# A change to a kernel

A Trainium2 kernel in Tile for eight cores. Each change is traced through the code before it is run; then its result is given, and at the end why.

## The inputs

From the reference program:

~~~python
kernel_name = 'mk_cond_resid_d2_seqx_r4_fb6a28'
~~~

The reference program's inputs, by name, type and shape, before any split over the cores:

~~~text
x: bfloat16 [4, 512, 256]
cond_1024: bfloat16 [4, 256]
L0_cond_w_q: bfloat16 [256, 256]
L0_cond_b_q: bfloat16 [256]
L0_cond_w_k: bfloat16 [256, 256]
L0_cond_b_k: bfloat16 [256]
L0_cond_w_v: bfloat16 [256, 256]
L0_cond_b_v: bfloat16 [256]
L0_cond_w_o: bfloat16 [256, 256]
L0_cond_b_o: bfloat16 [256]
L0_cond_w_f1: bfloat16 [256, 1024]
L0_cond_b_f1: bfloat16 [1024]
L0_cond_w_f2: bfloat16 [1024, 256]
L0_cond_b_f2: bfloat16 [256]
L0_cond_w_ada: bfloat16 [256, 1536]
L0_cond_b_ada: bfloat16 [1536]
L1_cond_Wx: bfloat16 [256, 1024]
L1_cond_Wh: bfloat16 [256, 1024]
L1_cond_b: bfloat16 [1024]
~~~

## The kernel

This version passes the check below.

~~~python
import math
import concourse.bass as bass
from concourse import mybir
AF = mybir.ActivationFunctionType
ALU = mybir.AluOpType
AX = mybir.AxisListType
F32 = mybir.dt.float32
BF = mybir.dt.bfloat16
N_ITER = 10
LAG = 3
NCH = 4
def _beta(a, b):
    return math.exp(math.lgamma(a) + math.lgamma(b) - math.lgamma(a + b))
RATIO = _beta(8.0, 0.5) / _beta(128.0, 0.5)
EPS = 1e-7
MAXT = 1.0 - 1e-05
CLIP = 0.5 * math.log((1.0 + MAXT) / (1.0 - MAXT))
def input_shard_spec():
    b = ("core_a", "core_b")
    return {"x": (b, None, None), "cond_1024": (b, None)}
def kernel(tc, ins, outs):
    nc = tc.nc
    V, A, P, G = nc.vector, nc.scalar, nc.tensor, nc.gpsimd
    out = outs[0]
    pid = nc.partition_id()
    par = nc.s_assert_within(pid % 2, 0, 1) if hasattr(nc, "s_assert_within") else pid % 2
    import contextlib
    es = contextlib.ExitStack()
    es2 = contextlib.ExitStack()
    sb = es.enter_context(tc.sbuf_pool(name="sb", bufs=1))
    def T(shape, dt, name):
        return sb.tile(shape, dt, name=name)
    nc.scalar.preload_act_table_set("natural_log_exp_and_others")
    xb = T([128, 4, 256], BF, "xb")
    x_own = ins["x"][0, bass.ds(par * 256, 256), :].rearrange("(j p) d -> p j d", p=128)
    x_oth = ins["x"][0, bass.ds((1 - par) * 256, 256), :].rearrange("(j p) d -> p j d", p=128)
    condT = T([128, 2], BF, "condT")
    w_ada = T([128, 2, 1536], BF, "w_ada")
    b_ada = T([1, 1536], BF, "b_ada")
    wqkv = T([128, 2, 768], BF, "wqkv")
    bqkv = T([1, 768], BF, "bqkv")
    wo = T([128, 2, 256], BF, "wo")
    bo = T([1, 256], BF, "bo")
    wf1 = T([128, 2, 1024], BF, "wf1")
    bf1 = T([1, 1024], BF, "bf1")
    wf2 = T([128, 8, 256], BF, "wf2")
    bf2 = T([1, 256], BF, "bf2")
    wx = T([128, 2, 1024], BF, "wx")
    bx = T([1, 1024], BF, "bx")
    wh = T([128, 2, 1024], BF, "wh")
    def kview(name):
        return ins[name].rearrange("(k p) n -> p k n", p=128)
    def row(name):
        return ins[name].rearrange("(o n) -> o n", o=1)
    nc.sync.dma_start(out=xb[:, 0:2, :], in_=x_own)
    nc.scalar.dma_start(out=xb[:, 2:4, :], in_=x_oth)
    with nc.allow_non_contiguous_dma(reason="small transposed vector"):
        nc.scalar.dma_start(out=condT[:], in_=ins["cond_1024"].rearrange("o (k p) -> p (o k)", p=128))
    nc.scalar.dma_start(out=b_ada[:], in_=row("L0_cond_b_ada"))
    nc.sync.dma_start(out=w_ada[:, :, 0:512], in_=kview("L0_cond_w_ada")[:, :, 0:512])
    for n, nm in enumerate(["q", "k", "v"]):
        nc.sync.dma_start(out=wqkv[:, :, n * 256:(n + 1) * 256], in_=kview("L0_cond_w_" + nm))
    for n, nm in enumerate(["q", "k", "v"]):
        nc.sync.dma_start(out=bqkv[:, n * 256:(n + 1) * 256], in_=row("L0_cond_b_" + nm))
    nc.sync.dma_start(out=w_ada[:, :, 512:1536], in_=kview("L0_cond_w_ada")[:, :, 512:1536])
    for dst, nm in ((bo, "L0_cond_b_o"), (bf2, "L0_cond_b_f2"), (bf1, "L0_cond_b_f1"), (bx, "L1_cond_b")):
        nc.sync.dma_start(out=dst[:], in_=row(nm))
    for dst, nm in ((wo, "L0_cond_w_o"), (wf1, "L0_cond_w_f1"), (wf2, "L0_cond_w_f2"), (wx, "L1_cond_Wx"), (wh, "L1_cond_Wh")):
        nc.sync.dma_start(out=dst[:], in_=kview(nm))
    ident = T([128, 128], BF, "ident")
    ones = T([128, 256], BF, "ones")
    tiny = T([128, 1], F32, "tiny")
    lfloor = T([128, 1], F32, "lfloor")
    V.memset(ones[:], 1.0)
    G.memset(tiny[:], EPS * EPS)
    G.memset(lfloor[:], 2.0 * math.log(EPS))
    G.memset(ident[:], 1.0)
    G.affine_select(out=ident[:], in_=ident[:], pattern=[[1, 128]], base=0, channel_multiplier=-1,
                    compare_op=ALU.is_equal, fill=0.0)
    pads = [T([128, 16, 32], BF, f"pad{i}") for i in range(6)]
    vaug = [T([128, 16, 17], BF, f"vaug{t}") for t in range(4)]
    for i in (0, 2, 1, 3, 4, 5):
        G.memset(pads[i][:], 0.0)
    for i in range(2, 6):
        G.memset(pads[i][:, :, 16:17], 1.0)
    for t in range(4):
        G.memset(vaug[t][:, :, 16:17], 1.0)
    cnt = [0]
    ET = mybir.EngineType
    def small(n, nm="s"):
        cnt[0] += 1
        return T([128, n], F32, f"{nm}{cnt[0]}")
    def act(o, i, f, **kw):
        return A.activation(o, i, f, **kw)
    def inv_norm(S, n, scale):
        r = small(n, "iv")
        act(r[:], S, AF.Ln, bias=tiny[:], scale=scale)
        act(r[:], r[:], AF.Exp, scale=-0.5)
        return r
    def clip_scale(S, n):
        r = inv_norm(S, n, 1.0 / (CLIP * CLIP))
        V.tensor_scalar(out=r[:], in0=r[:], scalar1=1.0, scalar2=None, op0=ALU.min)
        return r
    junk = T([128, 2048], BF, "junk")
    jk = [0]
    def sumsq(src, dst, w=256):
        o = 256 * (jk[0] % 8)
        jk[0] += 1
        act(junk[:, o:o + w], src, AF.Square, accum_out=dst)
    def log_layernorm_y(Sx, mean, var, n):
        L, nn, l1, l2 = small(n, "L"), small(n, "n"), small(n, "la"), small(n, "lb")
        act(L[:], Sx, AF.Ln, bias=tiny[:])
        yield
        act(nn[:], L[:], AF.Exp, scale=0.5)
        yield
        V.tensor_scalar(out=nn[:], in0=nn[:], scalar1=EPS, scalar2=MAXT, op0=ALU.max, op1=ALU.min)
        yield
        act(l1[:], nn[:], AF.Ln, bias=1.0)
        yield
        act(l2[:], nn[:], AF.Ln, bias=1.0, scale=-1.0)
        yield
        V.tensor_tensor(out=l1[:], in0=l1[:], in1=l2[:], op=ALU.subtract)
        yield
        V.reciprocal(l1[:], l1[:])
        yield
        w, rs = small(n, "w"), small(n, "rs")
        V.scalar_tensor_tensor(out=w[:], in0=l1[:], scalar=4e-6, in1=l1[:], op0=ALU.mult, op1=ALU.mult)
        yield
        V.scalar_tensor_tensor(out=w[:], in0=Sx, scalar=EPS * EPS, in1=w[:], op0=ALU.max, op1=ALU.mult)
        yield
        V.tensor_tensor(out=w[:], in0=w[:], in1=var, op=ALU.add)
        yield
        act(w[:], w[:], AF.Ln)
        yield
        act(rs[:], w[:], AF.Exp, scale=-0.5)
        yield
        return rs
    def run(gen):
        while True:
            try:
                next(gen)
            except StopIteration as e:
                return e.value
    def log_layernorm(*a):
        return run(log_layernorm_y(*a))
    x1f = [T([128, 256], F32, f"x1f{t}") for t in range(2)]
    x1T = [T([128, 2, 128], BF, f"x1T{t}") for t in range(2)]
    Sx = T([128, 4], F32, "Sx")
    adaB = [T([128, 2, 256], BF, f"ada{n}") for n in range(3)]
    condB = T([128, 2, 128], BF, "condB")
    boB, bf2B = T([128, 256], BF, "boB"), T([128, 256], BF, "bf2B")
    xg0 = [T([128, 256], F32, f"xg0{t}") for t in range(2)]
    with tc.psum_pool(name="pa", bufs=1) as pa:
        def ada(n):
            ps = pa.tile([128, 2, 256], F32, name="ada_ps", tag="qk", bufs=4)
            pf = ps[:].rearrange("p a b -> p (a b)")
            for k in range(2):
                P.matmul(pf, condB[:, k, :], w_ada[:, k, n * 512:(n + 1) * 512], start=(k == 0), stop=False)
            P.matmul(pf, ones[0:1, 0:128], b_ada[0:1, n * 512:(n + 1) * 512], start=False, stop=True)
            for j in range(2):
                A.add(adaB[n][:, j, :], ps[:, j, :], 1.0) if (n, j) in ((0, 1), (2, 0)) else A.copy(adaB[n][:, j, :], ps[:, j, :])
        mv = T([128, 4, 2], F32, "mv0")
        V.tensor_copy(condB[:], condT[:].unsqueeze(2).to_broadcast([128, 2, 128]))
        for t in range(4):
            sumsq(xb[:, t, :], Sx[:, t:t + 1])
        for t in range(4):
            st = small(6, "bn")
            V.bn_stats(out=st[:], in_=xb[:, t, :])
            V.bn_aggr(out=mv[:, t, :], in_=st[:])
        rs = log_layernorm(Sx[:], mv[:, :, 0], mv[:, :, 1], 4)
        ada(0)
        u = [T([128, 256], BF, f"u{t}") for t in range(4)]
        xm = [T([128, 256], BF, f"xm{t}") for t in range(4)]
        xmT = [T([128, 2, 128], BF, f"xmT{t}") for t in range(4)]
        kT = T([128, 4, 4, 128], BF, "kT")
        qT = T([128, 2, 4, 128], BF, "qT")
        Su = [small(2, "Su") for _ in range(2)]
        for t in range(4):
            V.scalar_tensor_tensor(out=u[t][:], in0=xb[:, t, :], scalar=mv[:, t, 0:1], in1=adaB[0][:, 1, :],
                                   op0=ALU.subtract, op1=ALU.mult)
        for t in range(4):
            V.scalar_tensor_tensor(out=u[t][:], in0=u[t][:], scalar=rs[:, t:t + 1], in1=adaB[0][:, 0, :],
                                   op0=ALU.mult, op1=ALU.add)
            sumsq(u[t][:], Su[t // 2][:, t % 2:t % 2 + 1])
            if t % 2:
                cs = clip_scale(Su[t // 2][:], 2)
                for j in (t - 1, t):
                    V.tensor_scalar(out=xm[j][:], in0=u[j][:], scalar1=cs[:, j % 2:j % 2 + 1], scalar2=None, op0=ALU.mult)
        qks = []
        for t in range(4):
            lo = 0 if t < 2 else 256
            qk = pa.tile([128, 512], F32, name="qk_ps", tag="qk", bufs=4)
            qks.append(qk)
            P.matmul(qk[:, lo:512], ones[0:1, 0:128], bqkv[0:1, lo:512], start=True, stop=False)
            pt = pa.tile([128, 2, 128], BF, name="xT_ps", tag="tp", bufs=2)
            for k in range(2):
                P.transpose(pt[:, k, :], xm[t][:, k * 128:(k + 1) * 128], ident[:])
            A.copy(xmT[t][:], pt[:])
            for k in range(2):
                P.matmul(qk[:, lo:512], xmT[t][:, k, :], wqkv[:, k, lo:512], start=False, stop=(k == 1))
        def head_factors(srcs, w, name):
            nh = w // 16
            N = nh * len(srcs)
            g = N // 16
            sh = small(N + g, "sh")
            for j, src in enumerate(srcs):
                sq = sb.tile([128, 512], F32, name="sq", tag="sq", bufs=3)
                act(sq[:, 0:w], src, AF.Square)
                V.tensor_reduce(out=sh[:, j * nh:(j + 1) * nh], in_=sq[:, 0:w].rearrange("p (h d) -> p h d", d=16), axis=AX.X, op=ALU.add)
            V.tensor_reduce(out=sh[:, N:N + g], in_=sh[:, 0:N].rearrange("p (g h) -> p g h", h=16), axis=AX.X, op=ALU.add)
            r = inv_norm(sh[:], N + g, 1.0 / (CLIP * CLIP))
            V.tensor_scalar(out=r[:, N:N + g], in0=r[:, N:N + g], scalar1=1.0, scalar2=RATIO, op0=ALU.min, op1=ALU.mult)
            fh = small(N, "fh")
            V.tensor_tensor(out=fh[:].rearrange("p (g h) -> p g h", h=16), in0=r[:, 0:N].rearrange("p (g h) -> p g h", h=16),
                            in1=r[:, N:N + g].unsqueeze(2).to_broadcast([128, g, 16]), op=ALU.min)
            return fh
        def scaled(dst, src, f):
            V.tensor_tensor(out=dst, in0=src.rearrange("p (h d) -> p h d", d=16), in1=f.unsqueeze(2).to_broadcast([128, 16, 16]), op=ALU.mult)
        def pad_T(pad, dst):
            pt = pa.tile([128, 4, 128], BF, name="qT_ps", tag="tp", bufs=2)
            for g in range(4):
                P.transpose(pt[:, g, :], pad[:, g * 4:(g + 1) * 4, :].rearrange("p h d -> p (h d)"), ident[:])
            A.copy(dst, pt[:])
        for t in range(2):
            f = head_factors([qks[t][:]], 512, "qk")
            scaled(pads[t][:, :, 0:16], qks[t][:, 0:256], f[:, 0:16])
            scaled(pads[2 + t][:, :, 0:16], qks[t][:, 256:512], f[:, 16:32])
            pad_T(pads[t], qT[:, t])
            pad_T(pads[2 + t], kT[:, :, t, :])
        f = head_factors([qks[2][:, 256:512], qks[3][:, 256:512]], 256, "k")
        for t in (2, 3):
            scaled(pads[2 + t][:, :, 0:16], qks[t][:, 256:512], f[:, (t - 2) * 16:(t - 1) * 16])
            pad_T(pads[2 + t], kT[:, :, t, :])
        for pr in range(2):
            vp = pa.tile([128, 2, 256], F32, name="v_ps", tag="v", bufs=2)
            for j in range(2):
                P.matmul(vp[:, j, :], ones[0:1, 0:128], bqkv[0:1, 512:768], start=True, stop=False)
                for k in range(2):
                    P.matmul(vp[:, j, :], xmT[2 * pr + j][:, k, :], wqkv[:, k, 512:768], start=False, stop=(k == 1))
            fv = head_factors([vp[:].rearrange("p a b -> p (a b)")], 512, "v")
            for j in range(2):
                scaled(vaug[2 * pr + j][:, :, 0:16], vp[:, j, :], fv[:, 16 * j:16 * j + 16])
        ada(1)
        ada(2)
        ps = pa.tile([128, 2, 256], F32, name="ada_ps", tag="qk", bufs=4)
        for j, (brow, dst) in enumerate(((bo, boB), (bf2, bf2B))):
            P.matmul(ps[:, j, :], ones[0:1, 0:128], brow[:], start=True, stop=True)
            A.copy(dst[:], ps[:, j, :])
        for t in range(2):
            G.tensor_tensor(out=xg0[t][:], in0=xb[:, t, :], in1=adaB[1][:, 0, :], op=ALU.mult)
    qTa = [[T([128, 128], BF, f"qTa{t}{g}") for g in range(4)] for t in range(2)]
    osb = [T([128, 16, 17], F32, f"osb{t}") for t in range(2)]
    def mobius(t, lin, pre, biasB, gB, xgv, xbase, S_base, dst, add=None):
        ol, go, xa = [T([128, 256], F32, f"{nm}{cnt[0]}_{t}") for nm in ("ol", "go", "xal")]
        jk2 = T([128, 256], F32, f"jk2_{cnt[0]}_{t}")
        S, xg, om, Sh = small(2, "S"), small(1, "xg"), small(1, "om"), small(1, "Sh")
        V.tensor_scalar(out=om[:], in0=S_base, scalar1=-1.0, scalar2=1.0, op0=ALU.mult, op1=ALU.add)
        yield
        V.scalar_tensor_tensor(out=ol[:], in0=lin, scalar=pre, in1=biasB, op0=ALU.mult, op1=ALU.add)
        yield
        sumsq(ol[:], S[:, 0:1])
        yield
        V.tensor_tensor(out=go[:], in0=ol[:], in1=gB, op=ALU.mult)
        yield
        sumsq(go[:], S[:, 1:2])
        yield
        V.scalar_tensor_tensor(out=jk2[:], in0=ol[:], scalar=1.0, in1=xgv, op0=ALU.mult, op1=ALU.mult, accum_out=xg[:])
        yield
        L, d, n2, W = small(2, "L"), small(1, "d"), small(1, "n2"), small(1, "W")
        act(L[:], S[:], AF.Ln, bias=tiny[:])
        yield
        V.tensor_scalar(out=d[:], in0=L[:, 0:1], scalar1=-2.0 * math.log(CLIP), scalar2=0.0, op0=ALU.add, op1=ALU.max)
        yield
        V.scalar_tensor_tensor(out=n2[:], in0=L[:, 1:2], scalar=d[:], in1=lfloor[:], op0=ALU.subtract, op1=ALU.max)
        yield
        V.tensor_tensor(out=d[:], in0=d[:], in1=n2[:], op=ALU.add)
        yield
        na, e, th, ty, rc = small(1, "na"), small(1, "e"), small(1, "th"), small(1, "ty"), small(1, "rc")
        act(na[:], n2[:], AF.Exp, scale=0.5)
        yield
        act(e[:], na[:], AF.Exp, scale=-2.0)
        yield
        act(W[:], d[:], AF.Exp, scale=-0.5)
        yield
        V.tensor_scalar(out=rc[:], in0=e[:], scalar1=1.0, scalar2=None, op0=ALU.add)
        yield
        V.tensor_scalar(out=th[:], in0=e[:], scalar1=-1.0, scalar2=1.0, op0=ALU.mult, op1=ALU.add)
        yield
        V.reciprocal(rc[:], rc[:])
        yield
        V.tensor_tensor(out=th[:], in0=th[:], in1=rc[:], op=ALU.mult)
        yield
        A1, y2h, den = small(1, "A1"), small(1, "y2h"), small(1, "den")
        V.tensor_tensor(out=ty[:], in0=th[:], in1=W[:], op=ALU.mult)
        yield
        V.scalar_tensor_tensor(out=y2h[:], in0=th[:], scalar=0.5, in1=th[:], op0=ALU.mult, op1=ALU.mult)
        yield
        V.tensor_scalar(out=A1[:], in0=xg[:], scalar1=ty[:], scalar2=0.5, op0=ALU.mult, op1=ALU.add)
        yield
        V.scalar_tensor_tensor(out=den[:], in0=y2h[:], scalar=S_base, in1=A1[:], op0=ALU.mult, op1=ALU.add)
        yield
        V.tensor_scalar(out=den[:], in0=den[:], scalar1=0.5 * EPS, scalar2=None, op0=ALU.max)
        yield
        V.reciprocal(den[:], den[:])
        yield
        al, be = small(1, "al"), small(1, "be")
        V.scalar_tensor_tensor(out=al[:], in0=A1[:], scalar=y2h[:], in1=den[:], op0=ALU.add, op1=ALU.mult)
        yield
        V.scalar_tensor_tensor(out=be[:], in0=ty[:], scalar=om[:], in1=den[:], op0=ALU.mult, op1=ALU.mult)
        yield
        V.tensor_scalar(out=be[:], in0=be[:], scalar1=0.5, scalar2=None, op0=ALU.mult)
        yield
        if add is None:
            act(xa[:], xbase, AF.Identity, scale=al[:])
            yield
        else:
            V.scalar_tensor_tensor(out=xa[:], in0=xbase, scalar=al[:], in1=add, op0=ALU.mult, op1=ALU.add)
            yield
        V.scalar_tensor_tensor(out=dst, in0=go[:], scalar=be[:], in1=xa[:], op0=ALU.mult, op1=ALU.add)
        yield
    def transposed(pool, src, dst, eng=None):
        pt = pool.tile([128, 2, 128], BF, name="t_ps", tag="tp", bufs=1)
        for k in range(2):
            P.transpose(pt[:, k, :], src[:, k * 128:(k + 1) * 128], ident[:])
        (eng or A.copy)(dst[:], pt[:])
    def clip_scale_y(S, n):
        r = inv_norm(S, n, 1.0 / (CLIP * CLIP))
        yield
        V.tensor_scalar(out=r[:], in0=r[:], scalar1=1.0, scalar2=None, op0=ALU.min)
        yield
        return r
    def post(t, pool, mtag, nb):
        def mt(shape, nm):
            return pool.tile(shape, F32, name=nm, tag=mtag, bufs=nb)
        o = osb[t]
        ro, ro2, red, F = small(16, "ro"), small(16, "ro2"), small(16, "red"), small(16, "F")
        sqo = T([128, 16, 16], F32, f"sqo{t}")
        V.reciprocal(ro[:], o[:, :, 16])
        yield
        act(sqo[:], o[:, :, 0:16], AF.Square)
        yield
        V.tensor_tensor(out=ro2[:], in0=ro[:], in1=ro[:], op=ALU.mult)
        yield
        V.tensor_reduce(out=red[:], in_=sqo[:], axis=AX.X, op=ALU.add)
        yield
        V.tensor_tensor(out=ro2[:], in0=red[:], in1=ro2[:], op=ALU.mult)
        yield
        r = inv_norm(ro2[:], 16, (RATIO / CLIP) ** 2)
        yield
        V.scalar_tensor_tensor(out=F[:], in0=r[:], scalar=1.0 / RATIO, in1=ro[:], op0=ALU.min, op1=ALU.mult)
        yield
        tb = T([128, 16, 16], BF, f"tb{t}")
        V.tensor_tensor(out=tb[:], in0=o[:, :, 0:16], in1=F[:].unsqueeze(2).to_broadcast([128, 16, 16]), op=ALU.mult)
        yield
        tT = T([128, 2, 128], BF, f"tT{t}")
        transposed(pool, tb[:].rearrange("p h d -> p (h d)"), tT)
        yield
        F2, St, jj = small(16, "F2"), small(1, "St"), small(16, "jj")
        V.tensor_tensor(out=F2[:], in0=F[:], in1=F[:], op=ALU.mult)
        yield
        V.scalar_tensor_tensor(out=jj[:], in0=F2[:], scalar=1.0, in1=red[:], op0=ALU.mult, op1=ALU.mult, accum_out=St[:])
        yield
        cst = yield from clip_scale_y(St[:], 1)
        ol = mt([128, 256], "ol_ps")
        for k in range(2):
            P.matmul(ol[:], tT[:, k, :], wo[:, k, :], start=(k == 0), stop=(k == 1))
        xa = T([128, 256], F32, f"xa{t}")
        yield from mobius(t, ol[:], cst[:], boB[:], adaB[1][:, 0, :], xg0[t][:], xb[:, t, :], Sx[:, t:t + 1], xa[:])
        st, mv2, y = small(6, "bn"), small(2, "mv"), T([128, 256], F32, f"y{t}")
        V.bn_stats(out=st[:], in_=xa[:])
        yield
        Sa = small(1, "Sa")
        sumsq(xa[:], Sa[:])
        yield
        V.bn_aggr(out=mv2[:], in_=st[:])
        yield
        V.scalar_tensor_tensor(out=y[:], in0=xa[:], scalar=mv2[:, 0:1], in1=adaB[2][:, 0, :], op0=ALU.subtract, op1=ALU.mult)
        yield
        xg1 = T([128, 256], F32, f"xg1{t}")
        G.tensor_tensor(out=xg1[:], in0=xa[:], in1=adaB[2][:, 1, :], op=ALU.mult)
        yield
        rs2 = yield from log_layernorm_y(Sa[:], mv2[:, 0:1], mv2[:, 1:2], 1)
        Su2, ub = small(1, "Su"), T([128, 256], BF, f"ub{t}")
        V.scalar_tensor_tensor(out=y[:], in0=y[:], scalar=rs2[:], in1=adaB[1][:, 1, :], op0=ALU.mult, op1=ALU.add)
        yield
        sumsq(y[:], Su2[:])
        yield
        cs2 = yield from clip_scale_y(Su2[:], 1)
        V.tensor_scalar(out=ub[:], in0=y[:], scalar1=cs2[:], scalar2=None, op0=ALU.mult)
        yield
        uT = T([128, 2, 128], BF, f"uT{t}")
        transposed(pool, ub, uT)
        yield
        f1T = [T([128, 4, 128], BF, f"f1T{t}{j}") for j in range(2)]
        sqf = [T([128, 4, 128], BF, f"sqf{t}{j}") for j in range(2)]
        for j in range(2):
            fp = mt([128, 4, 128], "f1_ps")
            for c in range(4):
                c0 = (4 * j + c) * 128
                for k in range(2):
                    P.matmul(fp[:, c, :], wf1[:, k, c0:c0 + 128], uT[:, k, :], start=(k == 0), stop=False)
                P.matmul(fp[:, c, :], bf1[0:1, c0:c0 + 128], ones[0:1, 0:128], start=False, stop=True)
            V.tensor_copy(f1T[j][:], fp[:])
            yield
            act(sqf[j][:], fp[:], AF.Square)
            yield
        nrm = pool.tile([128, 1], F32, name="nrm_ps", tag="tp", bufs=1)
        f2 = mt([128, 256], "f2_ps")
        for c in range(8):
            P.matmul(nrm[:], sqf[c // 4][:, c % 4, :], ones[:, 0:1], start=(c == 0), stop=(c == 7))
        for c in range(8):
            P.matmul(f2[:], f1T[c // 4][:, c % 4, :], wf2[:, c, :], start=(c == 0), stop=(c == 7))
        cf = yield from clip_scale_y(nrm[:], 1)
        yield from mobius(t, f2[:], cf[:], bf2B[:], adaB[2][:, 1, :], xg1[:], xa[:], Sa[:], x1f[t][:], add=xb[:, t, :])
        x1b = T([128, 256], BF, f"x1b{t}")
        V.tensor_copy(x1b[:], x1f[t][:])
        yield
        transposed(pool, x1b, x1T[t], V.tensor_copy)
        yield
    with tc.psum_pool(name="pb", bufs=1) as pb, tc.manual_schedule(engines={ET.PE, ET.Activation, ET.DVE}):
        ops = [None, None]
        sts, pTs = {}, {}
        NH = 32
        def hd(k):
            return k // 16, (k % 16) // 4, k % 4
        def score_max(k):
            t, g, h = hd(k)
            s = pb.tile([128, 512], F32, name="s_ps", tag="s", bufs=3)
            P.matmul(s[:], qT[32 * h:32 * h + 32, t, g, :], kT[32 * h:32 * h + 32, g, :, :].rearrange("p a b -> p (a b)"),
                     start=True, stop=True)
            V.tensor_reduce(out=pads[t][:, 4 * g + h, 16:17], in_=s[:], axis=AX.X, op=ALU.max, negate=True)
        def aug(t, g):
            pt = pb.tile([128, 128], BF, name="qTa_ps", tag="tp", bufs=1)
            P.transpose(pt[:], pads[t][:, g * 4:(g + 1) * 4, :].rearrange("p h d -> p (h d)"), ident[:])
            A.copy(qTa[t][g][:], pt[:])
        def probs(k):
            t, g, h = hd(k)
            st = pb.tile([128, 4, 128], F32, name="st_ps", tag="st", bufs=2)
            for kt in range(4):
                P.matmul(st[:, kt, :], kT[32 * h:32 * h + 32, g, kt, :], qTa[t][g][32 * h:32 * h + 32, :], start=True, stop=True)
            pTs[k] = sb.tile([128, 4, 128], BF, name="pT", tag="pT", bufs=4)
            act(pTs[k][:], st[:], AF.Exp, scale=0.25)
        def weighted(k):
            t, g, h = hd(k)
            if k % 16 == 0:
                ops[t] = pb.tile([128, 16, 17], F32, name="o_ps", tag="o", bufs=1)
            for kt in range(4):
                P.matmul(ops[t][:, k % 16, :], pTs[k][:, kt, :], vaug[kt][:, k % 16, :], start=(kt == 0), stop=(kt == 3))
            if k % 16 == 15:
                A.copy(osb[t][:], ops[t][:])
        posts = []
        for k in range(NH + 8):
            if k < NH:
                score_max(k)
            if k >= 4 and k % 4 == 0 and k <= NH:
                aug(*hd(k - 4)[:2])
            if 6 <= k < NH + 6:
                probs(k - 6)
            if k >= 8:
                weighted(k - 8)
            if k == 24:
                posts.append(post(0, pb, "m", 1))
            if posts:
                next(posts[0])
                if k >= NH:
                    next(posts[0])
        posts.append(post(1, pb, "s", 3))
        while posts:
            for p in list(posts):
                try:
                    next(p)
                except StopIteration:
                    posts.remove(p)
    n = 256 // NCH
    W = n + 1
    ev = T([128, 8, 512], BF, "ev")
    with tc.psum_pool(name="pd", bufs=1) as pd:
        gates = [0, 1, 3, 2]
        acc = [[pd.tile([128, 2, 2, n], F32, name=f"acc{c}{b}") for b in range(2)] for c in range(NCH)]
        HD = [T([128, 257, 2], BF, f"HD{p}") for p in range(2)]
        Hb = [[T([128, n, 2], BF, f"H{p}{c}") for c in range(NCH)] for p in range(2)]
        Hf = T([128, 256, 2], BF, "Hf")
        IF = [T([128, 2, 2, W], BF, f"IF{c}") for c in range(NCH)]
        D1 = [T([128, 2, W], BF, f"D1{c}") for c in range(NCH)]
        C = [T([128, 2, W], F32, f"C{c}") for c in range(NCH)]
        GG = [T([128, 2, n], BF, f"GG{c}") for c in range(NCH)]
        OO = [T([128, n, 2], BF, f"OO{c}") for c in range(NCH)]
        TC = [T([128, n, 2], BF, f"TC{c}") for c in range(NCH)]
        for c in range(NCH):
            G.memset(IF[c][:], 0.0)
            G.memset(D1[c][:], 0.0)
        EV = [T([128, 9, 4], F32, f"EV{k}") for k in range(N_ITER - LAG + 1)]
        SD = [T([128, 4], F32, f"SD{k}") for k in range(N_ITER)]
        G.memset(EV[0][:], 0.0)
        for k in range(N_ITER - LAG + 1):
            if k:
                G.memset(EV[k][:, 8, 2:4], 0.0)
            G.tensor_copy(EV[k][:, 8, 0:2], condT[:])
        gpid = nc.gpsimd.partition_id()
        gpar = gpid % 2
        idx = nc.s_assert_within(nc.gpsimd.snap(8 + gpar * (gpid - 9)), 0, 8)
        def bnd(k, lo):
            return EV[k][:, bass.ds(idx, 1), lo:lo + 2].rearrange("p o c -> p (o c)")
        def hview(c, p, last):
            return Hf[:, c * n:(c + 1) * n, :] if last else Hb[p][c][:]
        def gate_mms(c, w, rhs, ncol, start):
            for b in range(2):
                first = start
                for gi in range(2):
                    for hf in range(2):
                        c0 = gates[2 * b + gi] * 256 + hf * 128
                        for k in range(2):
                            P.matmul(acc[c][b][:, gi, hf, 0:ncol], w[:, k, c0:c0 + 128], rhs(k), start=first, stop=False,
                                     skip_group_check=True)
                            first = False
                        if start:
                            P.matmul(acc[c][b][:, gi, hf, :], bx[0:1, c0:c0 + 128], ones[0:1, 0:n], start=False, stop=False,
                                     skip_group_check=True)
        NX = N_ITER - LAG
        cc = es2.enter_context(tc.collective(replica_groups=[list(range(8))], shared_outs=[EV[k + 1][:, 0:8, :] for k in range(NX)] + [ev[:]],
                                             sems=NX + 1))
        with tc.manual_schedule(engines={ET.Pool, ET.PE, ET.Activation, ET.DVE}):
            G.tensor_copy(HD[0][:, 0, :], bnd(0, 0))
            G.tensor_copy(D1[0][:, :, 0], bnd(0, 2))
            incs = {}
            NS = N_ITER * NCH
            cur = 0
            for s in range(N_ITER * NCH + 2):
                it, c = divmod(s, NCH)
                live = it < N_ITER
                pit, pcn = divmod(s - 1, NCH)
                if live:
                    if it == 0:
                        gate_mms(c, wx, lambda k: x1T[c * n // 128][:, k, (c * n) % 128:(c * n) % 128 + n], n, True)
                        if c == 0:
                            gate_mms(c, wh, lambda k: HD[0][:, 0:1, k], 1, False)
                    else:
                        gate_mms(c, wh, lambda k: HD[it % 2][:, c * n:(c + 1) * n, k], n, False)
                    if c:
                        G.tensor_copy(D1[c][:, :, 0], C[c - 1][:, :, W - 1])
                    act(IF[c][:, :, :, 1:W], acc[c][0][:], AF.Sigmoid)
                    act(GG[c][:], acc[c][1][:, 0], AF.Tanh)
                if 1 <= s <= NS:
                    act(TC[pcn][:].rearrange("p n h -> p h n"), C[pcn][:, :, 1:W], AF.Tanh)
                if live:
                    act(OO[c][:].rearrange("p n h -> p h n"), acc[c][1][:, 1], AF.Sigmoid)
                    V.tensor_tensor(out=D1[c][:, :, 1:W], in0=IF[c][:, 0, :, 1:W], in1=GG[c][:], op=ALU.mult)
                if s >= 2:
                    qit, qc = divmod(s - 2, NCH)
                    if qit < N_ITER - 1:
                        hd = HD[(qit + 1) % 2][:, qc * n + 1:(qc + 1) * n + 1, :]
                        hv = hview(qc, qit % 2, False)
                        if qit == 0:
                            V.tensor_copy(hd, hv)
                        else:
                            V.tensor_tensor(out=hd, in0=hv, in1=hview(qc, 1 - qit % 2, False), op=ALU.subtract)
                if live:
                    V.tensor_tensor_scan(C[c][:].rearrange("p a b -> p (a b)"), IF[c][:, 1].rearrange("p a b -> p (a b)"),
                                         D1[c][:].rearrange("p a b -> p (a b)"), initial=0.0, op0=ALU.mult, op1=ALU.add)
                if 1 <= s <= NS:
                    V.tensor_tensor(out=hview(pcn, pit % 2, pit == N_ITER - 1), in0=OO[pcn][:], in1=TC[pcn][:], op=ALU.mult)
                if live and c == 1 and 1 <= it <= NX:
                    j = it - 1
                    G.tensor_copy(SD[j][:, 0:2], Hb[j % 2][NCH - 1][:, n - 1, :])
                    G.tensor_copy(SD[j][:, 2:4], C[NCH - 1][:, :, W - 1])
                    incs[j] = cc.remote_dma_broadcast_einops(EV[it][:, 0:8, :], SD[j][:], remote_sem=cc.sems[j], repeat="R p f -> S p R f")
                if live and c == 2 and it + 1 < N_ITER:
                    src = max(it + 2 - LAG, 0)
                    hb = HD[(it + 1) % 2][:, 0, :]
                    if src != cur:
                        cc.wait_inc(cc.sems[src - 1], incs[src - 1], acquire=[EV[src][:, 0:8, :]])
                        G.tensor_tensor(out=hb, in0=bnd(src, 0), in1=bnd(cur, 0), op=ALU.subtract)
                        G.tensor_copy(D1[0][:, :, 0], bnd(src, 2))
                        cur = src
                    else:
                        G.memset(hb, 0.0)
    with tc.psum_pool(name="pe", bufs=1) as pd:
        ob = T([128, 2, 256], BF, "ob")
        for c in range(2):
            pt = pd.tile([128, 2, 128], BF, name="h_ps", tag="h", bufs=2)
            for hf in range(2):
                P.transpose(pt[:, hf, :], Hf[:, c * 128:(c + 1) * 128, hf], ident[:])
            V.tensor_tensor(out=ob[:, c, :], in0=pt[:].rearrange("p a b -> p (a b)"), in1=x1f[c][:], op=ALU.add)
        inc = cc.remote_dma_broadcast_einops(ev[:], ob[:].rearrange("p a b -> p (a b)"), remote_sem=cc.sems[NX], repeat="R p f -> S p R f")
        cc.wait_inc(cc.sems[NX], inc, acquire=[ev[:]])
        es2.close()
        nc.sync.dma_start(out=out.rearrange("b (h j p) d -> p (b h) j d", h=2, p=128),
                          in_=ev[:].rearrange("p r (j d) -> p r j d", j=2))
    es.close()
~~~

## The check

Each version is built for the chip and then run in the instruction-level simulator with its race detector on. The run must end, and the outputs must be finite and agree with the reference within bounds. A version can fail by a data race, a semaphore race, a deadlock, NaN or inf, wrong values, a read of memory that it has not written, or a refusal by the build. The simulator fills memory that was never written with NaN and refuses most reads of bytes that still belong to an earlier tile. Tile gives a tile its slot at its first write; tiles of one tag take their slots in the order in which the code first writes them, while other ready work may be reordered; a deadlock over slots is found when the kernel is built.

## Change 1, to the kernel above

~~~diff
--- before.py
+++ after.py
@@ -42,11 +42,11 @@
     wo = T([128, 2, 256], BF, "wo")
     bo = T([1, 256], BF, "bo")
     wf1 = T([128, 2, 1024], BF, "wf1")
-    bf1 = T([1, 1024], BF, "bf1")
+    bf1 = [T([4, 128], BF, f"bf1{j}") for j in range(2)]
     wf2 = T([128, 8, 256], BF, "wf2")
     bf2 = T([1, 256], BF, "bf2")
     wx = T([128, 2, 1024], BF, "wx")
-    bx = T([1, 1024], BF, "bx")
+    bx = [T([4, 128], BF, f"bx{j}") for j in range(2)]
     wh = T([128, 2, 1024], BF, "wh")
     def kview(name):
         return ins[name].rearrange("(k p) n -> p k n", p=128)
@@ -63,8 +63,11 @@
     for n, nm in enumerate(["q", "k", "v"]):
         nc.sync.dma_start(out=bqkv[:, n * 256:(n + 1) * 256], in_=row("L0_cond_b_" + nm))
     nc.sync.dma_start(out=w_ada[:, :, 512:1536], in_=kview("L0_cond_w_ada")[:, :, 512:1536])
-    for dst, nm in ((bo, "L0_cond_b_o"), (bf2, "L0_cond_b_f2"), (bf1, "L0_cond_b_f1"), (bx, "L1_cond_b")):
+    for dst, nm in ((bo, "L0_cond_b_o"), (bf2, "L0_cond_b_f2")):
         nc.sync.dma_start(out=dst[:], in_=row(nm))
+    for dst, nm in ((bf1, "L0_cond_b_f1"), (bx, "L1_cond_b")):
+        for j in range(2):
+            nc.sync.dma_start(out=dst[j][:], in_=ins[nm].rearrange("(b r p) -> b r p", b=2, p=128)[j])
     for dst, nm in ((wo, "L0_cond_w_o"), (wf1, "L0_cond_w_f1"), (wf2, "L0_cond_w_f2"), (wx, "L1_cond_Wx"), (wh, "L1_cond_Wh")):
         nc.sync.dma_start(out=dst[:], in_=kview(nm))
     ident = T([128, 128], BF, "ident")
@@ -77,6 +80,12 @@
     G.memset(ident[:], 1.0)
     G.affine_select(out=ident[:], in_=ident[:], pattern=[[1, 128]], base=0, channel_multiplier=-1,
                     compare_op=ALU.is_equal, fill=0.0)
+    block = {}
+    for w in (128, 64):
+        bl = block[w] = T([4, 4 * w], BF, f"block{w}")
+        G.memset(bl[:], 1.0)
+        G.affine_select(out=bl[:], in_=bl[:], pattern=[[1, 4 * w]], base=0, channel_multiplier=-w, compare_op=ALU.is_ge, fill=0.0)
+        G.affine_select(out=bl[:], in_=bl[:], pattern=[[-1, 4 * w]], base=w - 1, channel_multiplier=w, compare_op=ALU.is_ge, fill=0.0)
     pads = [T([128, 16, 32], BF, f"pad{i}") for i in range(6)]
     vaug = [T([128, 16, 17], BF, f"vaug{t}") for t in range(4)]
     for i in (0, 2, 1, 3, 4, 5):
@@ -389,17 +398,21 @@
         V.tensor_scalar(out=ub[:], in0=y[:], scalar1=cs2[:], scalar2=None, op0=ALU.mult)
         yield
         uT = T([128, 2, 128], BF, f"uT{t}")
+        def f1_bias(j):
+            fp = mt([128, 4, 128], "f1_ps")
+            P.matmul(fp[:].rearrange("p a b -> p (a b)"), bf1[j][:], block[128][:], start=True, stop=False, skip_group_check=True)
+            return fp
+        fps = [f1_bias(j) for j in range(min(nb, 2))]
         transposed(pool, ub, uT)
         yield
         f1T = [T([128, 4, 128], BF, f"f1T{t}{j}") for j in range(2)]
         sqf = [T([128, 4, 128], BF, f"sqf{t}{j}") for j in range(2)]
         for j in range(2):
-            fp = mt([128, 4, 128], "f1_ps")
+            fp = fps[j] if j < len(fps) else f1_bias(j)
             for c in range(4):
                 c0 = (4 * j + c) * 128
                 for k in range(2):
-                    P.matmul(fp[:, c, :], wf1[:, k, c0:c0 + 128], uT[:, k, :], start=(k == 0), stop=False)
-                P.matmul(fp[:, c, :], bf1[0:1, c0:c0 + 128], ones[0:1, 0:128], start=False, stop=True)
+                    P.matmul(fp[:, c, :], wf1[:, k, c0:c0 + 128], uT[:, k, :], start=False, stop=(k == 1), skip_group_check=True)
             V.tensor_copy(f1T[j][:], fp[:])
             yield
             act(sqf[j][:], fp[:], AF.Square)
@@ -417,7 +430,8 @@
         yield
         transposed(pool, x1b, x1T[t], V.tensor_copy)
         yield
-    with tc.psum_pool(name="pb", bufs=1) as pb, tc.manual_schedule(engines={ET.PE, ET.Activation, ET.DVE}):
+    pb = es.enter_context(tc.psum_pool(name="pb", bufs=1))
+    with tc.manual_schedule(engines={ET.PE, ET.Activation, ET.DVE}):
         ops = [None, None]
         sts, pTs = {}, {}
         NH = 32
@@ -443,11 +457,11 @@
         def weighted(k):
             t, g, h = hd(k)
             if k % 16 == 0:
-                ops[t] = pb.tile([128, 16, 17], F32, name="o_ps", tag="o", bufs=1)
+                ops[t] = pb.tile([128, 512], F32, name="o_ps", tag="o", bufs=1)[:, 0:272].rearrange("p (h d) -> p h d", d=17)
             for kt in range(4):
                 P.matmul(ops[t][:, k % 16, :], pTs[k][:, kt, :], vaug[kt][:, k % 16, :], start=(kt == 0), stop=(kt == 3))
             if k % 16 == 15:
-                A.copy(osb[t][:], ops[t][:])
+                A.copy(osb[t][:], ops[t])
         posts = []
         for k in range(NH + 8):
             if k < NH:
@@ -464,19 +478,37 @@
                 next(posts[0])
                 if k >= NH:
                     next(posts[0])
-        posts.append(post(1, pb, "s", 3))
+        posts.append(post(1, pb, "st", 2))
+        n = 256 // NCH
+        acc = [[pb.tile([128, 512], F32, name=f"acc{c}", tag="s" if c < 3 else "o", bufs=3 if c < 3 else 1)[:, 256 * b:256 * b + 256]
+                .rearrange("p (g h n) -> p g h n", g=2, h=2) for b in range(2)] for c in range(NCH)]
+        for c in range(NCH):
+            for b in range(2):
+                P.matmul(acc[c][b].rearrange("p g h n -> p (g h n)"), bx[b][:], block[64][:], start=(b == 0), stop=False,
+                         skip_group_check=True)
+        def gate_mms(c, w, rhs, ncol):
+            for b in range(2):
+                for gi in range(2):
+                    for hf in range(2):
+                        c0 = (2 * b + gi) * 256 + hf * 128
+                        for k in range(2):
+                            P.matmul(acc[c][b][:, gi, hf, 0:ncol], w[:, k, c0:c0 + 128], rhs(k), start=False, stop=False,
+                                     skip_group_check=True)
+        def xw(t):
+            for c in range(t * NCH // 2, (t + 1) * NCH // 2):
+                gate_mms(c, wx, lambda k: x1T[t][:, k, (c * n) % 128:(c * n) % 128 + n], n)
+        done = 0
         while posts:
             for p in list(posts):
                 try:
                     next(p)
                 except StopIteration:
                     posts.remove(p)
-    n = 256 // NCH
+                    xw(done)
+                    done += 1
     W = n + 1
     ev = T([128, 8, 512], BF, "ev")
-    with tc.psum_pool(name="pd", bufs=1) as pd:
-        gates = [0, 1, 3, 2]
-        acc = [[pd.tile([128, 2, 2, n], F32, name=f"acc{c}{b}") for b in range(2)] for c in range(NCH)]
+    if True:
         HD = [T([128, 257, 2], BF, f"HD{p}") for p in range(2)]
         Hb = [[T([128, n, 2], BF, f"H{p}{c}") for c in range(NCH)] for p in range(2)]
         Hf = T([128, 256, 2], BF, "Hf")
@@ -503,19 +535,6 @@
             return EV[k][:, bass.ds(idx, 1), lo:lo + 2].rearrange("p o c -> p (o c)")
         def hview(c, p, last):
             return Hf[:, c * n:(c + 1) * n, :] if last else Hb[p][c][:]
-        def gate_mms(c, w, rhs, ncol, start):
-            for b in range(2):
-                first = start
-                for gi in range(2):
-                    for hf in range(2):
-                        c0 = gates[2 * b + gi] * 256 + hf * 128
-                        for k in range(2):
-                            P.matmul(acc[c][b][:, gi, hf, 0:ncol], w[:, k, c0:c0 + 128], rhs(k), start=first, stop=False,
-                                     skip_group_check=True)
-                            first = False
-                        if start:
-                            P.matmul(acc[c][b][:, gi, hf, :], bx[0:1, c0:c0 + 128], ones[0:1, 0:n], start=False, stop=False,
-                                     skip_group_check=True)
         NX = N_ITER - LAG
         cc = es2.enter_context(tc.collective(replica_groups=[list(range(8))], shared_outs=[EV[k + 1][:, 0:8, :] for k in range(NX)] + [ev[:]],
                                              sems=NX + 1))
@@ -531,19 +550,18 @@
                 pit, pcn = divmod(s - 1, NCH)
                 if live:
                     if it == 0:
-                        gate_mms(c, wx, lambda k: x1T[c * n // 128][:, k, (c * n) % 128:(c * n) % 128 + n], n, True)
                         if c == 0:
-                            gate_mms(c, wh, lambda k: HD[0][:, 0:1, k], 1, False)
+                            gate_mms(c, wh, lambda k: HD[0][:, 0:1, k], 1)
                     else:
-                        gate_mms(c, wh, lambda k: HD[it % 2][:, c * n:(c + 1) * n, k], n, False)
+                        gate_mms(c, wh, lambda k: HD[it % 2][:, c * n:(c + 1) * n, k], n)
                     if c:
                         G.tensor_copy(D1[c][:, :, 0], C[c - 1][:, :, W - 1])
-                    act(IF[c][:, :, :, 1:W], acc[c][0][:], AF.Sigmoid)
-                    act(GG[c][:], acc[c][1][:, 0], AF.Tanh)
+                    act(IF[c][:, :, :, 1:W], acc[c][0], AF.Sigmoid)
+                    act(GG[c][:], acc[c][1][:, 1], AF.Tanh)
                 if 1 <= s <= NS:
                     act(TC[pcn][:].rearrange("p n h -> p h n"), C[pcn][:, :, 1:W], AF.Tanh)
                 if live:
-                    act(OO[c][:].rearrange("p n h -> p h n"), acc[c][1][:, 1], AF.Sigmoid)
+                    act(OO[c][:].rearrange("p n h -> p h n"), acc[c][1][:, 0], AF.Sigmoid)
                     V.tensor_tensor(out=D1[c][:, :, 1:W], in0=IF[c][:, 0, :, 1:W], in1=GG[c][:], op=ALU.mult)
                 if s >= 2:
                     qit, qc = divmod(s - 2, NCH)
@@ -574,10 +592,10 @@
                         cur = src
                     else:
                         G.memset(hb, 0.0)
-    with tc.psum_pool(name="pe", bufs=1) as pd:
+    if True:
         ob = T([128, 2, 256], BF, "ob")
         for c in range(2):
-            pt = pd.tile([128, 2, 128], BF, name="h_ps", tag="h", bufs=2)
+            pt = pb.tile([128, 2, 128], BF, name="h_ps", tag="tp", bufs=1)
             for hf in range(2):
                 P.transpose(pt[:, hf, :], Hf[:, c * 128:(c + 1) * 128, hf], ident[:])
             V.tensor_tensor(out=ob[:, c, :], in0=pt[:].rearrange("p a b -> p (a b)"), in1=x1f[c][:], op=ALU.add)
~~~

### Trace

1. The hunks in order:
- `bf1` and `bx` become lists of two [4,128] BF tiles.
- Their loads become four sync DMAs of a `(b r p)` view.
- `block[128]` and `block[64]` are new [4,512] and [4,256] masks, built on Pool.
- In `post`, the f1 bias becomes one opening matmul per tile, placed before the transpose of `ub` for the first `min(nb, 2)` tiles.
- `pb` moves into `es` and stays open to the end.
- `o_ps` grows to a full bank and is used as a view.
- `post(1)` uses tag `st` with 2 slots.
- `acc` moves into `pb` under tags `s` (3) and `o` (1). Bias matmuls seed it, and `xw` adds the x product as each post ends.
- Pools `pd` and `pe` go; the gate order changes; the final transposes use tag `tp`.

2. Bias loads. The view is `ins[nm].rearrange("(b r p) -> b r p", b=2, p=128)[j]`. With 1024 elements, r is 4, so the slice is [4,128] and matches `dst[j]`. Row r of tile j holds elements 512j+128r onward, which is f1 chunk 4j+r. For `bx` it is gate 2j+r//2, half r%2. The shapes agree.

3. Masks. Each is memset to 1.0, then two selects keep `col - w*r >= 0` and `w-1 - col + w*r >= 0`. Row 2 at w=64 keeps columns 128 to 191. So `bf1[j].T @ block[128]` gives out[m, 128r+i] = bias[512j+128r+m], as wanted. K is 4 for both operands, both start at partition 0, and both are SBUF bf16, which the PE accepts. Pool touches only SBUF here. All writes go to named tiles before PE reads them, and Tile orders them.

4. f1 accumulation. The bias matmul has `start=True` over all 512 fp32 columns of one bank, so it clears and then sets every bit. The later `start=False` matmuls therefore add, which the Trainium skill's PSUM page states for a write without first_mm. Each f1 tile fills a whole bank, so no other group shares it.

5. Are there slots for f1 in `post(0)`, where nb=1? `ol_ps` is last read in the first `mobius`, and `f1_bias(0)` follows it. `fps` has one entry. At j=1 `f1_bias(1)` comes after the copy and Square of the first tile, and `f2_ps` after both. The single `m` slot rotates in program order.

6. `post(1)`, with nb=2 on tag `st`: `probs` stops at k=37, before this generator is advanced. `ol_ps` takes one slot, `f1_bias(0)` the other, and `f1_bias(1)` takes that of `ol_ps` after its reads in `mobius`. `f2_ps` then follows the Square of j=0. No tile is needed before its predecessor can end.

7. Banks of `pb`: s 3, tp 1, st 2, o 1, m 1, which makes 8 in all. `o_ps` as [128,512] F32 is 2048 bytes, one bank, and its 272 columns view as 16×17. It still fits.

8. Gate order. With b=1, gi=0 is now gate 2 and gi=1 is gate 3. Before, `gates = [0, 1, 3, 2]` put gate 3 at index 0, read by Tanh. Now Tanh reads `acc[c][1][:, 1]` (gate 3) and the `OO` Sigmoid reads `[:, 0]` (gate 2). The meaning is preserved.

9. The `acc` tiles. The expression is `[[pb.tile([128, 512], F32, name=f"acc{c}", tag="s" if c < 3 else "o", ...)[:, 256 * b:256 * b + 256]....rearrange(...) for b in range(2)] for c in range(NCH)]`. Does one tile serve both halves? The call `pb.tile(...)` stands inside the element of the inner comprehension, so it is evaluated for each b. That makes 8 tiles: six under `s` with 3 slots, two under `o` with 1 slot. The shared name does not join them, since each `tile()` call makes its own tile; `s_ps` itself repeats one name for 32 different tiles.

10. Slots are taken at the first write, so run the seeding loop:
- c=0, b=0: takes an `s` slot once an `s_ps` tile is released. Those are last read by `reduce`, so this is free to happen.
- c=0, b=1: second slot.
- c=1, b=0: third slot.
- c=1, b=1: a fourth `s` tile. It needs the release of `acc[0][0]`, `acc[0][1]` or `acc[1][0]`.

When is `acc[0][0]` released? After all its accessors, which include `xw(0)` and `act(IF[0]...)` in all ten iterations, the last at s=36. Its PE accessors, and the later ones of `acc[0][1]` and `acc[1][0]`, are issued after the c=1, b=1 seed, under `manual_schedule(engines={ET.PE, ...})`, so PE stands at that seed.

11. Could a freer order break the cycle? The accessors of `acc[0][0]` at it≥1 depend on data from the other chunks. At it=3, `D1[0]` and `HD` row 0 come from `bnd(1, ...)`, sent from `C[NCH - 1]` and `Hb[0][NCH - 1]`, which need `acc[3]`; the C chain in turn runs through chunk 1, hence `acc[1][1]`. So `acc[1][1]` waits for one of `acc[0][0]`, `acc[0][1]` and `acc[1][0]` to end, and each of them waits for `acc[1][1]`. The `o` tag repeats it: `acc[3][1]` waits for `acc[3][0]`. The cycle is certain.

12. Remaining places. `start=(b == 0)` would leave the b=1 seeds in separate banks without a clear, so stale bits could add to stale data; this is never reached. `xw(done)` runs as each post finishes, post 0 first, matching `x1T[0]`. The final `h_ps` on `tp` with one slot rotates through the DVE add. `es2.close()` precedes `es.close()`.

13. Weighing. Biases, masks, f1 and gate order hold. Eight long-lived `acc` tiles compete for four slots, and the fourth seed matmul cannot obtain a slot on any schedule. A slot cycle is found at build, before any value could be wrong, so a deadlock is expected.

Verdict before the run: it deadlocks (chance of passing: 3 in 100).

### Result

The version deadlocked.

~~~text
concourse.bass_interp.DeadlockException: Deadlock detected!
Tile acc1_1011 (needed by I-1019, InstMatmult from kernel.py::487) is waiting for a slot of tag 's' of pool 'pb' (bufs=3); all of that tag's slots are held by acc0_1008, acc0_1009, acc1_1010.
If the tiles on a line above must be live at the same time, raise bufs= for their tag or give some of them another tag.
Core 0, ins I-1020, InstMatmult from kernel.py::487 deadlocked waiting for instruction I-1019, InstMatmult from kernel.py::487 to start in instruction I-1020
Core 0, ins I-1021, InstMatmult from kernel.py::487 deadlocked waiting for instruction I-1020, InstMatmult from kernel.py::487 to start in instruction I-1021
Core 0, ins I-1054, InstMatmult from kernel.py::333 deadlocked waiting for instruction I-1023, InstMatmult from kernel.py::487 to start in instruction I-1054
Core 0, ins I-1055, InstMatmult from kernel.py::333 deadlocked waiting for instruction I-1054, InstMatmult from kernel.py::333 to start in instruction I-1055
Core 0, ins I-1056, InstTensorCopy from kernel.py::334 deadlocked waiting for instruction I-1054, InstMatmult from kernel.py::333 to complete in instruction I-1056
Core 0, ins I-1056, InstTensorCopy from kernel.py::334 deadlocked waiting for instruction I-1055, InstMatmult from kernel.py::333 to complete in instruction I-1056
Core 0, ins I-1066, InstActivation from kernel.py::103 deadlocked waiting for instruction I-1056, InstTensorCopy from kernel.py::334 to start in instruction I-1066
Core 0, ins I-1067, InstActivation from kernel.py::103 deadlocked waiting for instruction I-1066, InstActivati
~~~

## Trying a fix

Steps 9 and 10 found it: `pb.tile` runs once per `b`, so `acc0_1008`, `acc0_1009` and `acc1_1010` hold the three `s` slots and I-1019 cannot place `acc1_1011`. One tile per chunk, sliced for both halves, is needed; this also mends `o`.

~~~diff
--- before.py
+++ after.py
@@ -481,6 +481,6 @@
         posts.append(post(1, pb, "st", 2))
         n = 256 // NCH
-        acc = [[pb.tile([128, 512], F32, name=f"acc{c}", tag="s" if c < 3 else "o", bufs=3 if c < 3 else 1)[:, 256 * b:256 * b + 256]
-                .rearrange("p (g h n) -> p g h n", g=2, h=2) for b in range(2)] for c in range(NCH)]
+        accT = [pb.tile([128, 512], F32, name=f"acc{c}", tag="s" if c < 3 else "o", bufs=3 if c < 3 else 1) for c in range(NCH)]
+        acc = [[accT[c][:, 256 * b:256 * b + 256].rearrange("p (g h n) -> p g h n", g=2, h=2) for b in range(2)] for c in range(NCH)]
         for c in range(NCH):
             for b in range(2):
~~~

Four accumulators now meet four slots, three under `s` and one under `o`, after the last `s_ps` and `o_ps` reads. The `b=0` seed clears the shared bank's bits, so the `b=1` seed overwrites its own columns and later products add. The remaining risk is a fault hidden by the deadlock, in the swapped gates, the masks or the final `tp` slot; each traces clean, so a pass is likely. Chance of passing: 88 in 100.

The patched version passed the check.

The run confirms that the patched version builds without the slot deadlock and passes the check in the simulator; it was not run on a chip. The patch cures the fault and keeps every part of the change: no ordering or wait is added by hand, and both halves of a chunk share the one bank that the slices were written for. The masks, bias loads and gate order passed together, and no run tested any of them alone.

## Why change 1 failed

The deciding rule, which comes from Tile's slot allocation, is that a tile takes its slot at its first write and holds it until all its accessors are done. Before the change, each `acc` tile had its own name and so its own tag in pool `pd`, opened after `pb` had closed: eight tiles, each with a slot of its own, and no tag shared with an earlier tile. The build stops while the instructions are being ordered, so no program exists and nothing reaches a chip.

The trace in hindsight. The forecast of a deadlock was right, and steps 9 and 10 decided it. One remark in step 11 is too wide: it says that the accessors of `acc[0][0]` at it≥1 depend on data from the other chunks. At it=1 and it=2 row 0 of `HD` comes from `G.memset(hb, 0.0)` and the other rows that chunk 0 reads are its own, so such data first enter at it=3, the step's own example. The cycle stands without it, since the PE order of step 10 already closes it. Step 12 is right that the harm of the b=1 seeds without a clear is never reached: the seed of `acc[0][1]` already holds a slot when I-1019 stalls, but no run follows. That second fault is absent from the patched version, where the b=0 opener clears the shared bank. The first result settles the `s` cycle; the `o` repeat in step 11 lies later and was not run.

To carry over. When accumulators move into tags shared with earlier tiles, count how often `pool.tile` is evaluated inside a comprehension, and compare the tiles live together with `bufs`. A slice after the call does not make two evaluations share a bank.
